# A change to a kernel

A Trainium2 kernel in Tile. Each change is traced through the code before it is run; then its result is given, and at the end why.

## The inputs

From the reference program:

~~~python
kernel_name = 'mk_adj_seq_d2_adj_512_3ed22e'
def setup_inputs(seed: int = 0):
    np.random.seed(seed)
    _w = jnp.asarray
    def _rec_inputs():
        import jax
        import jax.numpy as jnp
        _gk = jax.random.key(seed)
        x = 7.22e-05 + 1 * jax.random.normal(jax.random.fold_in(_gk, 1), (64, 256, 512), jnp.float32)
        _a = jax.random.bernoulli(jax.random.fold_in(_gk, 2), 0.03125, (64, 256, 256))
        _a = jnp.logical_or(_a, jnp.swapaxes(_a, -1, -2))
        _a = jnp.logical_or(_a, jnp.eye(256, dtype=bool))
        _af = _a.astype(jnp.float32)
        adj = _af
        return x, adj
    x, adj = _rec_inputs()
    def _L0_gnn_setup():
        import jax, jax.numpy as jnp
        import numpy as np
        BS, N, H = (8, 2048, 512)
        NEG_INF = -1000000000.0
        LEAKY_SLOPE = 0.01
        key = jax.random.key(seed)
        ks = jax.random.split(key, 8)
        feats = jax.random.normal(ks[0], (BS, N, H), dtype=jnp.float32)
        adj = jax.random.randint(ks[1], (BS, N, N), 0, 2).astype(jnp.float32)
        adj = jnp.maximum(adj, jnp.eye(N, dtype=jnp.float32)[None])
        s = 1.0 / np.sqrt(H)
        return {'feats': feats, 'adj_mat': adj, 'fc_w': jax.random.normal(ks[2], (H, H), dtype=jnp.float32) * s, 'fc_b': jax.random.normal(ks[3], (H,), dtype=jnp.float32) * s, 'q_w': jax.random.normal(ks[4], (1, H), dtype=jnp.float32) * s, 'q_b': jax.random.normal(ks[5], (1,), dtype=jnp.float32) * s, 'k_w': jax.random.normal(ks[6], (1, H), dtype=jnp.float32) * s, 'k_b': jax.random.normal(ks[7], (1,), dtype=jnp.float32) * s}
    _L0_gnn_all = _L0_gnn_setup()
    _L0_gnn_in = {k: v for k, v in _L0_gnn_all.items() if k in ('fc_w', 'fc_b', 'q_w', 'q_b', 'k_w', 'k_b', )}
    del _L0_gnn_all
    def _L1_gnn_setup():
        import jax, jax.numpy as jnp
        import numpy as np
        NUM_HEADS = 8
        EPS = 1e-09
        key = jax.random.key(seed)
        ks = jax.random.split(key, 8)
        B, N, D = (2, 2048, 512)
        s = 1.0 / np.sqrt(D)
        x = jax.random.normal(ks[0], (B, N, D), dtype=jnp.float32)
        adjacency = jax.random.uniform(ks[1], (B, N, N), dtype=jnp.float32)
        W_q = jax.random.normal(ks[2], (D, D), dtype=jnp.float32) * s
        W_k = jax.random.normal(ks[3], (D, D), dtype=jnp.float32) * s
        W_v = jax.random.normal(ks[4], (D, D), dtype=jnp.float32) * s
        b_q = jnp.zeros((D,), jnp.float32)
        b_k = jnp.zeros((D,), jnp.float32)
        b_v = jnp.zeros((D,), jnp.float32)
        w_g = jax.random.normal(ks[5], (2 * D,), dtype=jnp.float32) * (1.0 / np.sqrt(2 * D))
        b_g = jnp.zeros((), jnp.float32)
        return {'x': x, 'adjacency': adjacency, 'W_q': W_q, 'b_q': b_q, 'W_k': W_k, 'b_k': b_k, 'W_v': W_v, 'b_v': b_v, 'w_g': w_g, 'b_g': b_g}
    _L1_gnn_all = _L1_gnn_setup()
    _L1_gnn_in = {k: v for k, v in _L1_gnn_all.items() if k in ('W_q', 'b_q', 'W_k', 'b_k', 'W_v', 'b_v', 'w_g', 'b_g', )}
    del _L1_gnn_all
    return {
        "x": x,
        "adj": adj,
        "L0_gnn_fc_w": _L0_gnn_in["fc_w"],
        "L0_gnn_fc_b": _L0_gnn_in["fc_b"],
        "L0_gnn_q_w": _L0_gnn_in["q_w"],
        "L0_gnn_q_b": _L0_gnn_in["q_b"],
        "L0_gnn_k_w": _L0_gnn_in["k_w"],
        "L0_gnn_k_b": _L0_gnn_in["k_b"],
        "L1_gnn_W_q": _L1_gnn_in["W_q"],
        "L1_gnn_b_q": _L1_gnn_in["b_q"],
        "L1_gnn_W_k": _L1_gnn_in["W_k"],
        "L1_gnn_b_k": _L1_gnn_in["b_k"],
        "L1_gnn_W_v": _L1_gnn_in["W_v"],
        "L1_gnn_b_v": _L1_gnn_in["b_v"],
        "L1_gnn_w_g": _L1_gnn_in["w_g"],
        "L1_gnn_b_g": _L1_gnn_in["b_g"],
    }
~~~

## The kernel

This version passes the check below. Parts that the changes do not touch are left out, as marked.

~~~python
from contextlib import ExitStack
import concourse.bass as bass
import concourse.tile as tile
from concourse import act_sets
from concourse import mybir
from concourse.bass import ts
from concourse.masks import make_identity
from concourse._compat import with_exitstack
F32 = mybir.dt.float32
I32 = mybir.dt.int32
AF = mybir.ActivationFunctionType
ALU = mybir.AluOpType
AX = mybir.AxisListType
ENGINES = {getattr(mybir.EngineType, e) for e in ("PE", "DVE", "Activation", "Pool", "SP")}
P = 128
LOWEST = -3.4028234663852886e38
R_LOW, R_HIGH = 1e-20, 1e25
@with_exitstack
def kernel_body(
    ctx: ExitStack,
    tc: tile.TileContext,
    x: bass.AP,
# ... lines 23 to 38 left out
):
    nc = tc.nc
    NB, N, D = x.shape
    NH = 8
    HD = D // NH
    B = 32
    RS = P // 4
    NC = D // P
    TPG = N // P
    GP = 2
    T = GP * TPG
    TOK = GP * N
    NG = NB // GP
    SCALE = 1.0 / HD**0.5
    HALF = D // 2
    xf = x.rearrange("b n d -> (b n) d")
    af = adj.rearrange("b n m -> (b n) m")
    of = out.rearrange("b n d -> (b n) d")
    const = ctx.enter_context(tc.tile_pool(name="const", bufs=1))
    both = [i for i, a in enumerate(act_sets.SETS) if a.name == "natural_log_exp_and_others"]
# ... lines 59 to 63 left out
    ident = const.tile([P, P], F32, tag="ident", name="ident")
    make_identity(nc, ident)
    eps = const.tile([P, 1], F32, tag="eps", name="eps")
    nc.gpsimd.memset(eps, 1e-9)
    def column(src, tag, pool=const, q=nc.sync):
        t = pool.tile([P, NC], F32, tag=tag, name=tag)
        q.dma_start(t, src.rearrange("(c p) -> p c", p=P))
        return t
    def row(src, tag, pool=const):
        n = src.shape[0]
        t = pool.tile([P, n], F32, tag=tag, name=tag)
        nc.sync.dma_start(t, src.unsqueeze(0).to_broadcast([P, n]))
        return t
    def weights(src, tag, pool):
        t = pool.tile([P, NC, D], F32, tag=tag, name=tag)
        nc.sync.dma_start(t, src.rearrange("(c p) d -> p c d", p=P))
        return t
    def transposed_weights(w, pool, psum, copy):
        t = pool.tile([P, NC, D], F32, tag="fcT", name="fcT")
        for hc in range(NC):
            pt = psum.tile([P, 512], F32, tag="bank", name=f"pfc_{hc}")
            for oc in range(NC):
                nc.tensor.transpose(pt[:, ts(oc, P)], w[:, oc, ts(hc, P)], ident)
            copy(t[:, hc, :], pt)
        return t
    wk_row = const.tile([P, D], F32, tag="wk_row", name="wk_row")
    wq_row = const.tile([P, D], F32, tag="wq_row", name="wq_row")
    kqc = const.tile([P, 1], F32, tag="kqc", name="kqc")
    NR = 8
    recip0 = const.tile([P, NG, T], F32, tag="recip0", name="recip0")
    recip1 = const.tile([P, NR, GP, 2, N // B], F32, tag="recip1", name="recip1")
    def fast():
        main = ExitStack()
        with main:
            one = main.enter_context(tc.tile_pool(name="one", bufs=1))
            wts = main.enter_context(tc.tile_pool(name="wts", bufs=1))
            two = main.enter_context(tc.tile_pool(name="two", bufs=2))
            four = main.enter_context(tc.tile_pool(name="four", bufs=4))
            six = main.enter_context(tc.tile_pool(name="six", bufs=6))
            ps = main.enter_context(
                tc.tile_pool(name="ps", bufs=4, space=bass.MemoryType.PSUM)
            )
            psc = main.enter_context(
                tc.tile_pool(name="psc", bufs=2, space=bass.MemoryType.PSUM)
            )
            def bank(name):
                return ps.tile([P, 512], F32, tag="bank", name=name)
            def pair(name):
                return psc.tile([P, 2, 512], F32, tag="pair", name=name)
            dram = main.enter_context(
                tc.tile_pool(name="dram", bufs=2, space=bass.MemoryType.DRAM)
            )
            drams = main.enter_context(
                tc.tile_pool(name="drams", bufs=4, space=bass.MemoryType.DRAM)
            )
            def load_adj(g):
                a_sb = one.tile([P, TPG, GP * N // B, B], F32, tag="adj", name=f"adj_{g}")
                src = af[ts(g, TOK), :].rearrange(
                    "(b r) (j q c) -> q r j b c", r=B, q=P // B, c=B
                )
                for q in range(P // B):
                    nc.sync.dma_start(a_sb[q * B : (q + 1) * B], src[q])
                return a_sb
            def load_x(g):
                x_sb = one.tile([P, T, D], F32, tag="x", name=f"x_{g}")
                nc.sync.dma_start(x_sb, xf[ts(g, TOK), :].rearrange("(t p) d -> p t d", p=P))
                return x_sb
            ones = const.tile([P, 2, RS], F32, tag="ones", name="ones")
# ... lines 132 to 134 left out
            fc_nat = one.tile([P, T, D], F32, tag="xT", name="fc_nat")
            for c in range(NC):
                nc.scalar.dma_start(fc_nat[:, c, :], fc_w[ts(c, P), :])
            def rows_of_chunks(vectors, name, tag):
                t = one.tile([NC * len(vectors), P], F32, tag=tag, name=name)
                for n, v in enumerate(vectors):
                    nc.sync.dma_start(t[n * NC : (n + 1) * NC, :], v.rearrange("(c p) -> c p", p=P))
                return t
# ... lines 143 to 147 left out
            cols_0 = const.tile([P, 3 * NC], F32, tag="cols_0", name="cols_0")
            cols_1 = const.tile([P, 2 * NC], F32, tag="cols_1", name="cols_1")
            qw_col, kw_col, fcb_col = (cols_0[:, ts(n, NC)] for n in range(3))
            bq_col, bv_col = (cols_1[:, ts(n, NC)] for n in range(2))
            def columns(rows, cols, name):
                n = rows.shape[0]
                pt = bank(name)
                nc.tensor.transpose(pt[:, 0:n], rows, ident[0:n, 0:n])
                nc.vector.tensor_copy(cols, pt[:, 0:n])
# ... lines 157 to 161 left out
            def rows_of_x():
                pq, pk = bank("pq_row"), bank("pk_row")
                for oc in range(NC):
                    for p, col in ((pq, qw_col), (pk, kw_col)):
                        nc.tensor.matmul(
                            p, lhsT=col[:, oc : oc + 1].to_broadcast([P, P]), rhs=fc_nat[:, oc, :],
                            start=(oc == 0), stop=(oc == NC - 1),
                        )
                nc.scalar.copy(wq_row, pq)
                nc.scalar.copy(wk_row, pk)
            def constant():
                both = two.tile([P, NC], F32, tag="c", name="qk_col")
                part = two.tile([P, 2, T], F32, tag="kq", name="qk_fcb")
                nc.vector.tensor_tensor(both, qw_col, kw_col, ALU.add)
                nc.vector.tensor_tensor(both, both, fcb_col, ALU.mult)
                nc.vector.tensor_reduce(part[:, 0, 0:1], both, AX.X, ALU.add)
                pk = bank("pk")
                nc.tensor.matmul(
                    pk[:, 0:1], lhsT=part[:, 0, 0:1].to_broadcast([P, P]), rhs=ones[:, 0, 0:1],
                    start=True, stop=True,
                )
                return lambda: nc.vector.scalar_tensor_tensor(
                    kqc, pk[:, 0:1], qb, kb, ALU.add, ALU.add
                )
            def constants_of_projections():
# ... lines 187 to 195 left out
                rows = one.tile([P, HALF], F32, tag="st", name="pc_rows")
                nc.scalar.copy(rows, pc)
                def add():
                    pt = bank("pct")
                    for m in range(2):
                        nc.tensor.transpose(pt[:, ts(m, P)], rows[:, ts(m, P)], ident)
                    cols = pt[:, 0 : 2 * P].rearrange("p (m n r) -> p n m r", m=2, r=RS)
                    for n, col in enumerate((bq_col, bq_col, bv_col, bv_col)):
                        half = col[:, ts(n % 2, 2)]
                        nc.vector.tensor_tensor(half, half, cols[:, n, :, 0], ALU.add)
                    nc.vector.tensor_tensor(bv_col, bv_col, fcb_col, ALU.add)
                return add
            def block(w, r, c):
                return w[:, 2 * r : 2 * r + 2, c * HALF : (c + 1) * HALF]
            def blocks_of_weights(w, name):
                a11, a12, a21, a22 = (block(w, f, o) for o, f in ((0, 0), (0, 1), (1, 0), (1, 1)))
                s = wts.tile([P, 3, 2, HALF], F32, tag=f"{name}_s", name=f"{name}_s")
                a_w[name] = {1: a11, 2: a12, 3: s[:, 2], 4: a22, 5: a21, 6: s[:, 0], 7: s[:, 1]}
                return [
                    lambda: nc.vector.tensor_tensor(s[:, 1], a11, a21, ALU.subtract),
                    lambda: nc.vector.tensor_tensor(a21, a21, a22, ALU.add),
                    lambda: nc.vector.tensor_tensor(s[:, 0], a21, a11, ALU.subtract),
                    lambda: nc.vector.tensor_tensor(s[:, 2], a12, s[:, 0], ALU.subtract),
                ]
            def blocks_of_tokens(xT, name):
                b11, b12, b21, b22 = (block(xT, f, k) for f, k in ((0, 0), (0, 1), (1, 0), (1, 1)))
                s = one.tile([P, 4, 2, N], F32, tag="tb", name=name)
                sums = ((b12, b11), (b22, s[:, 0]), (b22, b12), (b21, s[:, 1]))
                def issue(n):
                    nc.vector.tensor_tensor(s[:, n], *sums[n], ALU.subtract)
                return {1: b11, 2: b21, 3: b22, 4: s[:, 3], 5: s[:, 0], 6: s[:, 1], 7: s[:, 2]}, issue
            def blocks_of_x1(xp, name):
                def by_pieces(b):
                    return b.rearrange("p (a n m) -> p a n m", a=P // B, m=B)
                def by_chunks(b):
                    return b.rearrange("p (t c n) -> p c t n", t=TPG, c=2)
                def place(b):
                    return b.rearrange("p (n a m) -> p a n m", a=P // B, m=B)
                b11, b12, b21, b22 = (xp[:, f, k] for f, k in ((0, 0), (0, 1), (1, 0), (1, 1)))
                s = one.tile([P, 4, TPG * HALF], F32, tag="tb", name=name)
# ... lines 236 to 238 left out
                xc = one.tile([P, 3, TPG * HALF], F32, tag="xT", name=f"{name}_c")
                def issue(n):
                    nc.vector.tensor_tensor(t[n], *sums[n], ALU.subtract)
                def copy(n):
                    nc.scalar.copy(place(xc[:, n]), (given[0], given[2], given[3])[n])
                def moving(b):
                    return b.rearrange("p (a t c m) -> p c t a m", a=P // B, t=TPG, m=B)
# ... lines 246 to 250 left out
            class Product:
                def __init__(self, name, a, b, out, rows, bias=None):
                    self.name, self.a, self.b, self.out = name, a, b, out
                    self.rows, self.bias = rows, bias
# ... lines 255 to 269 left out
                def fresh(self, n):
                    dst = bank(f"{self.name}_{n}").rearrange("p (m k) -> p m k", m=2)
                    self.add(n, dst, True)
                    return dst
                def read(self, dst, src, o):
                    if self.bias is None:
                        nc.scalar.copy(dst, src)
                        return
                    for m in range(2):
                        nc.scalar.activation(
                            dst[:, m], src[:, m], AF.Identity,
                            bias=self.bias[:, 2 * o + m : 2 * o + m + 1],
                        )
                def keep(self, src, o, n):
                    s = four.tile([P, 2, HALF], F32, tag="s", name=f"{self.name}_s{n}")
                    self.read(s, src, o)
                    return s
                def sum(self, o, k, src, s):
                    nc.vector.tensor_tensor(self.out(o, k), src, s, ALU.add)
                def p1(self):
                    self.r = self.fresh(1)
                def keep_1(self):
                    self.s1 = self.keep(self.r, 0, 1)
                def p2(self):
                    self.r1 = self.fresh(2)
                def sum_00(self):
                    self.sum(0, 0, self.r1, self.s1)
                def p6(self):
                    self.add(6, self.r, False)
                    self.s2 = self.keep(self.r, 1, 2)
                def p7(self):
                    self.r2 = self.fresh(7)
                def p5(self):
                    self.add(5, self.r, False)
                    self.s4 = self.keep(self.r, 1, 4)
                def sum_11(self):
                    self.sum(1, 1, self.r2, self.s4)
                def p3(self):
                    self.add(3, self.r, False)
                    self.read(self.out(0, 1), self.r, 0)
                def p4(self):
                    self.add(4, self.r2, False)
                def sum_10(self):
                    self.sum(1, 0, self.r2, self.s2)
            class Mixed(Product):
                def __init__(self, name, a, b, out, r):
                    super().__init__(name, a, b, out, True)
                    self.recip = r
                def keep(self, src, o, n):
                    k = n // 4
                    s = four.tile([P, 2, HALF], F32, tag="s", name=f"{self.name}_s{n}")
                    for m in range(2):
                        nc.scalar.mul(s[:, m], src[:, m], self.recip[:, TPG * k + m : TPG * k + m + 1])
                    nc.gpsimd.tensor_tensor(s, s, self.out(o, k), ALU.add)
                    return s
                def sum(self, o, k, src, s):
                    dst = self.out(o, k)
                    for m in range(2):
                        nc.vector.scalar_tensor_tensor(
                            dst[:, m], src[:, m], self.recip[:, TPG * k + m : TPG * k + m + 1],
                            s[:, m], ALU.mult, ALU.add,
                        )
                def p3(self):
                    self.add(3, self.r, False)
                def sum_01(self):
                    self.sum(0, 1, self.r, self.out(0, 1))
            def dot_rows(src, w_row, init, dst, name):
                junk = one.tile([P, D], F32, tag="junk", name=name)
                nc.vector.tensor_tensor_reduce(
                    out=junk, in0=src, in1=w_row, scale=1.0, scalar=init,
                    op0=ALU.mult, op1=ALU.add, accum_out=dst,
                )
            class Group:
                def __init__(self, g):
                    self.g = g
                    self.kq = two.tile([P, 2, T], F32, tag="kq", name=f"kq_{g}")
                def load_adj(self):
                    self.a = load_adj(self.g)
                def load_x(self):
                    self.x = load_x(self.g)
                def dot_k(self, t):
                    dot_rows(
                        self.x[:, t, :], wk_row, kqc, self.kq[:, 0, t : t + 1], f"jk_{self.g}_{t}"
                    )
                def dot_q(self, t):
                    dot_rows(
                        self.x[:, t, :], wq_row, 0.0, self.kq[:, 1, t : t + 1], f"jq_{self.g}_{t}"
                    )
                def adjt(self):
                    g = self.g
                    self.am = two.tile([P, TPG, GP, N], F32, tag="am", name=f"am_{g}")
                    self.e0 = one.tile([P, TPG, GP, N], F32, tag="e0", name=f"e0_{g}")
                    flat = "p j g i -> p (j g i)"
                    am, e0 = self.am.rearrange(flat), self.e0.rearrange(flat)
                    nc.vector.transpose(am, self.a.rearrange("p j b c -> p (j b c)"))
                    nc.vector.tensor_scalar(e0, am, 1.0, 1e9, ALU.subtract, ALU.mult)
                def add_eps(self):
                    am = self.am.rearrange("p j g i -> p (j g i)")
                    nc.scalar.activation(am, am, AF.Identity, bias=eps)
                def queries(self):
                    pt = bank(f"qrow_{self.g}")
                    for t in range(T):
                        nc.tensor.transpose(
                            pt[:, ts(t, P)], self.kq[:, 1, t : t + 1].to_broadcast([P, P]),
                            ident,
                        )
                    self.qrow = one.tile([P, P, T], F32, tag="qrow", name=f"qrow_{self.g}")
                    nc.scalar.copy(self.qrow.rearrange("p n t -> p t n"), pt.rearrange("p (t n) -> p t n", t=T))
                def spread(self):
                    q = dram.tile([TOK], F32, tag="q", name=f"q_{self.g}")
                    nc.sync.dma_start(q.rearrange("(p t) -> p t", p=P), self.kq[:, 1, :])
                    self.qrow = one.tile([P, P, T], F32, tag="qrow", name=f"qrow_{self.g}")
                    nc.sync.dma_start(
                        self.qrow.rearrange("p n t -> p (n t)"),
                        q.unsqueeze(0).to_broadcast([P, TOK]),
                    )
                def weights(self, jc):
                    e = self.e0[:, jc].rearrange("p g i -> p (g i)")
                    for gr in range(GP):
                        t = gr * TPG + jc
                        eg = self.e0[:, jc, gr].rearrange("p (t n) -> p t n", t=TPG)
                        nc.vector.scalar_tensor_tensor(
                            eg, self.qrow[:, :, ts(gr, TPG)].rearrange("p n t -> p t n"),
                            self.kq[:, 0, t : t + 1], eg, ALU.add, ALU.add,
                        )
                    nc.vector.scalar_tensor_tensor(e, e, 0.01, e, ALU.mult, ALU.max)
                    nc.scalar.activation(e, e, AF.Exp)
                def sums(self):
                    sm = bank(f"sm0_{self.g}")[:, 0:P]
                    for jc in range(TPG):
                        for t in range(T):
                            gr, ic = divmod(t, TPG)
                            nc.tensor.matmul(
                                sm[ts(t, RS), :], lhsT=ones[:, 0, :], rhs=self.e0[:, jc, gr, ts(ic, P)],
                                start=(jc == 0), stop=(jc == TPG - 1), tile_position=(0, t * RS),
                            )
                    self.sms = one.tile([P, P], F32, tag="sms", name=f"sms_{self.g}")
                    nc.scalar.copy(self.sms, sm)
                def recip(self):
                    pt = bank(f"rc_{self.g}")[:, 0:P]
                    nc.tensor.transpose(pt, self.sms, ident)
                    nc.vector.reciprocal(
                        recip0[:, self.g, :], pt.rearrange("p (t r) -> p t r", t=T)[:, :, 0]
                    )
                def mix(self, c):
                    g = self.g
                    if c == 0:
                        def of_tokens(src):
                            return lambda o, k: src[
                                :, TPG * k : TPG * (k + 1), o * HALF : (o + 1) * HALF
                            ]
                        self.yT = one.tile([P, NC, TOK], F32, tag="xT", name=f"yT_{g}")
# ... lines 422 to 426 left out
                    for gr in range(GP):
                        for j in range(TPG):
# ... lines 429 to 433 left out
                            )
                    nc.scalar.copy(self.yT[:, c, :], y)
                def features_first(self):
                    g = self.g
                    xT = one.tile([P, NC, TOK], F32, tag="qT", name=f"xT_{g}")
                    fp = one.tile([P, T, D], F32, tag="v", name=f"fp_{g}")
                    for t in range(T):
# ... lines 441 to 445 left out
                        )
                    fcT = transposed_weights(fc_nat, wts, ps, nc.scalar.copy)
                    for t in range(T):
                        self.dot_q(t)
                    def product(t):
                        pp = bank(f"fp_{g}_{t}")
                        for c in range(NC):
                            nc.tensor.matmul(
                                pp, lhsT=xT[:, c, ts(t, P)], rhs=fcT[:, c, :],
                                start=(c == 0), stop=(c == NC - 1),
                            )
                        nc.scalar.copy(fp[:, t, :], pp)
                    product(0)
                    self.queries()
# ... lines 460 to 470 left out
                    for name, wt in (("k", wk_sb), ("q", wq_sb)):
                        for issue in blocks_of_weights(wt, name):
                            issue()
                    self.sums()
                    product(3)
                    add_constants()
                    self.recip()
                    self.begin()
                    sums = blocks_of_weights(wv_sb, "v") + blocks_of_weights(fcT, "fc")
                    for t in range(T):
                        gr, ic = divmod(t, TPG)
                        po = bank(f"x1p_{g}_{t}")
                        for j in range(TPG):
# ... lines 484 to 486 left out
                            )
                        for issue in sums[2 * t : 2 * t + 2]:
                            issue()
                        nc.vector.scalar_tensor_tensor(
# ... lines 491 to 496 left out
                def begin(self):
                    g = self.g
                    def to(dst):
                        return lambda o, k: block(dst, o, k)
                    def to_v(o, k):
                        return self.v[:, TPG * k : TPG * (k + 1), o * HALF : (o + 1) * HALF]
                    self.d = {}
                    self.x1T = one.tile([P, 2, GP, TPG * HALF], F32, tag="x1T", name=f"x1T_{g}")
                    self.c = two.tile([P, T], F32, tag="c", name=f"c_{g}")
                    self.qT = one.tile([P, NC, TOK], F32, tag="qT", name=f"qT_{g}")
                    self.kT = one.tile([P, NC, TOK], F32, tag="kT", name=f"kT_{g}")
                    self.v = one.tile([P, T, D], F32, tag="v", name=f"v_{g}")
                    b, c, self.xsum, self.copy = blocks_of_x1(self.x1T, f"t1b_{g}")
                    self.pv = Product(f"pv_{g}", "v", c, to_v, True)
                    self.pq = Product(f"pq_{g}", "q", b, to(self.qT), False, bq_col)
                    self.pk = Product(f"pk_{g}", "k", b, to(self.kT), False)
                def send(self, o, k):
                    x1 = self.x[:, TPG * k : TPG * (k + 1), o * HALF : (o + 1) * HALF]
                    xt = two.tile([P, TPG * HALF], F32, tag="xt", name=f"xt_{self.g}_{o}{k}")
                    nc.vector.transpose(
                        xt.rearrange("p (q n m) -> p n q m", q=P // B, m=B), x1
                    )
                    d = drams.tile([P, TPG * HALF], F32, tag="x1", name=f"xd_{self.g}_{o}{k}")
                    nc.sync.dma_start(d, xt)
                    self.d[o, k] = d
                def fetch_by_act(self, o, k):
                    self.fetch(o, k, nc.scalar)
                def fetch(self, o, k, queue=nc.sync):
                    src = self.d[o, k].rearrange("(a r) (q n) -> q r a n", r=B, q=P // B)
                    dst = self.x1T[:, o, k].rearrange("(q r) (a n) -> q r a n", r=B, a=P // B)
                    for q in range(P // B):
                        queue.dma_start(dst[q], src[q])
                def x1t(self, t):
                    pt = bank(f"x1Tp_{self.g}_{t}")
                    for c in range(NC):
                        nc.tensor.transpose(pt[:, ts(c, P)], self.x[:, t, ts(c, P)], ident)
                    for f in range(2):
                        x1T = self.x1T[:, f, t // TPG].rearrange(
                            "p (a t c m) -> p t c a m", a=P // B, t=TPG, m=B
                        )
                        nc.scalar.copy(
                            x1T[:, t % TPG],
                            pt[:, ts(f, HALF)].rearrange("p (c a m) -> p c a m", c=2, m=B),
                        )
                def keys(self, t):
                    dot_rows(
                        self.x[:, t, :], wgc_row, 0.0, self.c[:, t : t + 1], f"jc_{self.g}_{t}"
                    )
                def residual(self, gr):
                    self.xv = one.tile([P, NC, N], F32, tag="oTs", name=f"xv_{self.g}_{gr}")
                    for c in range(NC):
                        nc.scalar.activation(
                            self.xv[:, c].rearrange("p (t a m) -> p t a m", t=TPG, m=B),
                            self.x1T[:, c // 2, gr].rearrange(
                                "p (a t c m) -> p c t a m", a=P // B, t=TPG, m=B
                            )[:, c % 2],
                            AF.Identity,
                            bias=bv_col[:, c : c + 1],
                        )
                def turn_residual(self, gr):
                    if gr == 0:
                        self.xb = {}
                    self.xb[gr] = two.tile([P, NC * N], F32, tag="xb", name=f"xb_{self.g}_{gr}")
                    nc.vector.transpose(self.xb[gr], self.xv.rearrange("p c i -> p (c i)"))
                def scores(self, u):
# ... lines 562 to 564 left out
                    for jc in range(TPG):
# ... lines 566 to 577 left out
                        if g == NG - 1 and u == 3:
                            if jc == 0:
                                last = one.tile([P, 2, 2, 2, N], F32, tag="x", name="e_last")
                            e = last[:, jc]
                        else:
                            e = six.tile([P, 2, 2, N], F32, tag="e", name=f"e_{g}_{u}_{jc}")
                        nc.scalar.activation(e, sc, AF.Exp, bias=self.c[:, t : t + 1], scale=SCALE)
                        self.e[u, jc] = e
                def factor(self, u, jc):
                    ef = self.e[u, jc].rearrange("p a b i -> p (a b) i")
                    nc.vector.tensor_tensor(
                        ef, ef,
                        self.am[:, jc, u // 2, :].unsqueeze(1).to_broadcast([P, 4, N]), ALU.mult,
                    )
                def both(self, u):
                    self.esum[u] = two.tile([P, 2, 2, N], F32, tag="es", name=f"es_{self.g}_{u}")
                    nc.vector.tensor_tensor(self.esum[u], self.e[u, 0], self.e[u, 1], ALU.add)
                def attend(self, gr):
                    g = self.g
                    self.oTs[gr] = one.tile([P, 2, 512], F32, tag="oTs", name=f"oTs_{g}_{gr}")
                    for hg in range(2):
                        po = bank(f"oT_{g}_{gr}_{hg}")
                        oT = po.rearrange("p (r i) -> p r i", r=2)
                        for pr in range(2):
                            for jc in range(TPG):
                                for par in range(2):
# ... lines 604 to 610 left out
                                    )
                        nc.scalar.copy(self.oTs[gr][:, hg, :], po)
                def sums_1(self, gr):
                    g = self.g
# ... lines 615 to 623 left out
                    self.sms1[gr] = one.tile([P, N], F32, tag="sms1", name=f"sms1_{g}_{gr}")
                    nc.scalar.copy(self.sms1[gr], sm)
                def sums_of_e(self, gr):
                    g = self.g
                    sm = bank(f"sm_{g}_{gr}")[:, 0:N]
                    for hg in range(2):
                        for jc in range(TPG):
                            for n in range(4):
                                nc.tensor.matmul(
                                    sm[ts(n, RS), :], lhsT=ones[:, hg, :],
                                    rhs=self.e[2 * gr + hg, jc][:, n // 2, n % 2, :],
                                    start=(hg == 0 and jc == 0), stop=(hg == 1 and jc == TPG - 1),
                                    tile_position=(0, n * RS), skip_group_check=True,
                                )
                    self.sms1[gr] = one.tile([P, N], F32, tag="sms1", name=f"sms1_{g}_{gr}")
                    nc.scalar.copy(self.sms1[gr], sm)
                def turn(self, gr):
                    g = self.g
                    self.osb = two.tile([P, NC * N], F32, tag="osb", name=f"osb_{g}_{gr}")
                    nc.vector.transpose(self.osb, self.oTs[gr].rearrange("p a i -> p (a i)"))
                def ratios_r(self, gr):
                    g, nb = self.g, N // B
                    rc = recip1[:, g % NR, gr]
                    nc.vector.reciprocal(rc, self.st.rearrange("p (b c) -> p c b", c=B)[:, 0:2, :])
                    rs = two.tile([P, 2, 2, nb], F32, tag="rs", name=f"rs_{g}_{gr}")
                    nc.vector.tensor_copy(rs, rc.unsqueeze(2).to_broadcast([P, 2, 2, nb]))
                    for q in range(4):
                        m = q ^ 1
                        nc.vector.tensor_copy(
                            rs[q * B : (q + 1) * B, :, m % 2, :], rc[m * B : (m + 1) * B]
                        )
                    self.rs = rs
                def divide(self, gr):
                    nb, rs = N // B, self.rs
                    blocks = self.osb.rearrange("p (m c) -> p m c", c=B)
                    nc.vector.tensor_tensor(
                        blocks, blocks,
                        rs.rearrange("p a n b -> p (a n b)").unsqueeze(2).to_broadcast(
                            [P, NC * nb, B]
                        ), ALU.mult,
                    )
                def complete(self, gr):
                    nc.vector.tensor_tensor(self.osb, self.osb, self.xb[gr], ALU.add)
                def ratios_t(self, gr):
                    self.st = one.tile([P, N], F32, tag="st", name=f"st_{self.g}_{gr}")
                    nc.vector.transpose(self.st, self.sms1[gr])
                def finish(self, gr):
                    g, nb = self.g, N // B
                    self.osb = two.tile([P, NC * N], F32, tag="osb", name=f"osb_{g}_{gr}")
                    for hg in range(2):
# ... lines 674 to 682 left out
                        nc.vector.tensor_tensor(o, o, self.xb[gr][:, ts(hg, 512)], ALU.add)
                    self.store(gr, 3 * (nc.scalar,) + (nc.sync,))
                def store(self, gr, queues=4 * (nc.sync,)):
                    dst = of[ts(self.g * GP + gr, N), :].rearrange(
                        "(b r) (n q c) -> q r n b c", r=B, q=P // B, c=B
                    )
                    src = self.osb.rearrange("p (n b c) -> p n b c", n=NC, c=B)
                    for q in range(P // B):
                        queues[q].dma_start(dst[q], src[q * B : (q + 1) * B])
            def in_range(lo, hi, name):
                n0, n1 = (hi - lo) * T, (hi - lo) * T * NH
                ok = two.tile([P, n0 + n1], F32, tag="es", name=f"ok_{name}")
                for src, a, b in ((recip0[:, lo:hi].rearrange("p g t -> p (g t)"), 0, n0),
                                  (recip1[:, lo % NR : lo % NR + hi - lo].rearrange(
                                      "p g a h b -> p (g a h b)"), n0, n0 + n1)):
                    nc.vector.tensor_scalar(ok[:, a:b], src, R_LOW, None, ALU.is_ge)
                    nc.vector.scalar_tensor_tensor(
                        ok[:, a:b], src, R_HIGH, ok[:, a:b], ALU.is_le, ALU.mult
                    )
                okp = const.tile([P, 1], F32, tag=f"okp_{name}", name=f"okp_{name}")
                nc.vector.tensor_reduce(okp, ok, AX.X, ALU.min)
                if "all" in checked:
                    nc.vector.tensor_tensor(okp, okp, checked["all"], ALU.min)
                checked["all"] = okp
            def attention_and_layer_0(A, F, X):
                A("pv.sum_11 scores:0 pv.p3 pv.p4 factor:0:0 factor:0:1 pv.sum_10 both:0")
                A("scores:1")
                F("mix:0 mix:1")
                A("factor:1:0 factor:1:1 both:1")
                F("ysum:0 mix:2 mix:3")
                A("scores:2 attend:0 sums_1:0")
                F("sums ysum:1 ysum:2 ysum:3")
                A("factor:2:0 factor:2:1 turn:0 ratios_t:0")
                F("pf.p1 recip pf.keep_1 pf.p2 pf.p6")
                A("both:2")
                F("pf.sum_00 begin send:0:0 fetch:0:0 pf.p7 pf.p5")
                A("ratios_r:0 divide:0 complete:0 scores:3")
                F("pf.sum_11 send:1:1 pf.p3 pf.sum_01 send:0:1")
                A("factor:3:0 factor:3:1")
                F("pq.p1 pq.keep_1 fetch_by_act:1:1 fetch:0:1 pf.p4")
                A("both:3")
                F("pf.sum_10 send:1:0 fetch:1:0")
                A("attend:1 sums_1:1")
                F("pk.p1 pk.keep_1")
            def check_ranges():
                in_range(NG - NR // 2, NG, "last")
                pk = bank("pok")
                nc.tensor.transpose(pk[0:1, 0:P], checked["all"], ident)
                def flag_ready():
                    oks = one.tile([1, 2], F32, tag="oks", name="oks")
                    nc.vector.tensor_reduce(oks[:, 0:1], pk[0:1, 0:P], AX.X, ALU.min)
                    nc.vector.tensor_copy(flag, oks[:, 0:1])
                return flag_ready
            checked = {}
            def step(a, f, n):
                def of(group):
                    def issue(pieces):
                        for piece in pieces.split():
                            name, *args = piece.split(":")
                            if group is None:
                                continue
                            target = group
                            if "." in name:
                                part, name = name.split(".")
                                target = getattr(group, part)
                            getattr(target, name)(*map(int, args))
                    return issue
                A, F, X = of(a), of(f), of(n)
                X("load_adj")
                if a is not None:
                    attention_and_layer_0(A, F, X)
                else:
                    f.features_first()
                    F("pq.p1 pq.keep_1 pk.p1 pk.keep_1")
                F("xsum:0 xsum:1 xsum:2 pq.p6 keys:2 keys:3 keys:0 keys:1")
                X("load_x")
                A("store:0")
                F("pq.p7 xsum:3")
                A("turn:1 ratios_t:1")
                F("pq.p2 pq.sum_00 pq.p5 pk.p2")
                A("ratios_r:1")
                F("pq.sum_11 copy:0 pq.p3 copy:1 copy:2")
                A("divide:1")
                F("pk.sum_00 pq.p4")
                A("complete:1 store:1")
                X("dot_q:0")
                F("pq.sum_10")
                X("dot_q:1 dot_q:2 dot_q:3 spread adjt")
                F("pk.p6 pk.p7 pk.p5 residual:0")
                X("dot_k:0 dot_k:1")
                F("pk.sum_11")
                X("dot_k:2 dot_k:3")
                F("turn_residual:0 pv.p1 pv.keep_1 pk.p3 residual:1 pk.p4 pk.sum_10")
                F("turn_residual:1")
                if n is None:
                    F("pv.p2 scores:0 pv.p6 pv.sum_00 factor:0:0 factor:0:1 scores:1 both:0 pv.p7")
                    F("factor:1:0 factor:1:1 both:1 scores:2 pv.p5 sums_1:0 scores:3 pv.sum_11")
                    F("ratios_t:0 ratios_r:0 factor:2:0 factor:2:1 pv.p3 pv.p4 factor:3:0 pv.sum_10")
                    F("factor:3:1 attend:0 turn:0 divide:0 complete:0 store:0 sums_of_e:1 attend:1")
                    F("ratios_t:1 ratios_r:1 finish:1")
                    check_ranges()()
                    return
                X("add_eps")
                F("pv.p2 pv.p6 pv.sum_00 pv.p7 pv.p5")
                X("weights:0 weights:1")
            with tc.manual_schedule(engines=ENGINES):
# ... lines 789 to 793 left out
                columns(rows_0, cols_0, "cols_0")
                rows_of_x()
                k_constant = constant()
                a, a_w = None, {}
                for g in range(NG):
                    n = Group(g + 1) if g + 1 < NG else None
                    step(a, f, n)
                    if a is not None and g < NG - 1 and (g % NR == 0 or g == NG - NR // 2):
                        lo = (g - 1) // NR * NR
                        in_range(lo, g, f"{g}")
                    a, f = f, n
    def general(pool):
        w = dict(
            fcb_row=row(fc_b, "fcb_row", pool), bv_row=row(b_v, "bv_row", pool),
# ... lines 808 to 815 left out
        with tc.tile_pool(name="gwps", bufs=2, space=bass.MemoryType.PSUM) as wps:
            fcT = transposed_weights(fc_nat, pool, wps, nc.vector.tensor_copy)
        with tc.For_i(0, NG, 1) as g, ExitStack() as stack:
            one = stack.enter_context(tc.tile_pool(name="gone", bufs=1))
            ps = stack.enter_context(
                tc.tile_pool(name="gps", bufs=4, space=bass.MemoryType.PSUM)
            )
            def bank(name):
                return ps.tile([P, 512], F32, tag="gbank", name=name)
            def tile_of(shape, name):
                return one.tile([P, *shape], F32, tag=name, name=name)
# ... lines 827 to 831 left out
            def transposed(src, name):
                dst = tile_of([NC, TOK], name)
                for c in range(NC):
                    pt = bank(f"{name}p{c}")
                    for t in range(T):
                        nc.tensor.transpose(pt[:, ts(t, P)], src[:, t, ts(c, P)], ident)
                    nc.vector.tensor_copy(dst[:, c, :], pt)
                return dst
            def product(dst, lhsT, rhs):
                for c in range(NC):
                    nc.tensor.matmul(
                        dst, lhsT=lhsT(c), rhs=rhs(c), start=(c == 0), stop=(c == NC - 1)
                    )
            def dots(src, w_row, init, name):
                dst = tile_of([T], name)
                for t in range(T):
                    junk = tile_of([D], "gjunk")
                    nc.vector.tensor_tensor_reduce(
                        out=junk, in0=src[:, t, :], in1=w_row, scale=1.0, scalar=init,
                        op0=ALU.mult, op1=ALU.add, accum_out=dst[:, t : t + 1],
                    )
                return dst
            def as_row(col, name):
                pt = bank(f"{name}p")
                for t in range(T):
                    nc.tensor.transpose(
                        pt[:, ts(t, P)], col[:, t : t + 1].to_broadcast([P, P]), ident
                    )
                dst = tile_of([TOK], name)
                nc.vector.tensor_copy(dst, pt)
                return dst
            def softmax(e, sums):
                mx = tile_of([1], "gmx")
                nc.vector.tensor_reduce(mx, e, AX.X, ALU.max, negate=True)
                nc.scalar.activation(e, e, AF.Exp, bias=mx, accum_out=sums)
            xT = transposed(x_sb, "gxT")
            kcol = dots(x_sb, wk_row, kqc, "gk")
# ... lines 869 to 875 left out
            for t in range(T):
                pf = bank(f"gpf{t}")
                product(pf, lambda c: xT[:, c, ts(t, P)], lambda c: fcT[:, c, :])
                nc.vector.tensor_tensor(fpg[:, t, :], pf, w["fcb_row"], ALU.add)
                e = e0[:, t, :]
                nc.vector.scalar_tensor_tensor(
# ... lines 882 to 932 left out
            for t in range(T):
                j0 = (t // TPG) * TPG
                for h in range(NH):
# ... lines 936 to 960 left out
                    )
            nc.sync.dma_start(of[tok, :].rearrange("(t p) d -> p t d", p=P), og)
    flag = const.tile([1, 1], I32, tag="flag", name="flag")
    fast()
    fine = nc.values_load(flag[0:1, 0:1], min_val=0, max_val=1,
                          skip_runtime_bounds_check_because="it is a product of comparisons")
    with tc.If(fine == 0):
        with tc.tile_pool(name="gw", bufs=1) as pool:
            general(pool)
_INS = [
# ... lines 971 to 975 left out
_OUTS = [((64, 256, 512), "float32")]
def kernel(**inputs):
# ... lines 978 to 984 left out
    for name in _INS:
# ... lines 986 to 989 left out
        args.append(nc.dram_tensor(f"in_{name}_dram", a.shape, _mybir.dt.from_np(a.dtype), kind="ExternalInput").ap())
    for i, (shape, dtype) in enumerate(_OUTS):
        dt = _mybir.dt.from_np(_np.dtype(dtype))
        args.append(nc.dram_tensor(f"out_{i}_dram", shape, dt, kind="ExternalOutput").ap())
# ... lines 994 to 999 left out
~~~

## The check

Each version is built for the chip and then run in the instruction-level simulator with its race detector on. The run must end, and the outputs must be finite and agree with the reference within bounds. A version can fail by a data race, a semaphore race, a deadlock, NaN or inf, wrong values, a read of memory that it has not written, or a refusal by the build. The simulator fills memory that was never written with NaN and refuses most reads of bytes that still belong to an earlier tile. Tile gives a tile its slot at its first write; tiles of one tag take their slots in the order in which the code first writes them, while other ready work may be reordered; a deadlock over slots is found when the kernel is built. The race detector takes semaphore waits and drains, with what follows from them, as order. Queue order serves between TensorE's matmuls and transposes, except in the row-tile case below; on another engine it does not order a compute instruction's write after an earlier compute instruction's read, whatever the distance. It also counts as data races, when nothing orders them, two engines on one PSUM bank and 32-partition quadrant, reads included; two matmuls from different row tiles of one tiling mode into one bank and quadrant; and two Pool instructions in which different Q7 cores both read or both write the same 16 partitions, the cores being counted from each operand's start partition. A wait on an engine's compute instruction covers its earlier compute instructions. Most reads of SBUF or PSUM bytes last written under another tensor's name are refused, padding included.

## Change 1, to the kernel above

~~~diff
--- before.py
+++ after.py
@@ -691,7 +691,7 @@
                         queues[q].dma_start(dst[q], src[q * B : (q + 1) * B])
             def in_range(lo, hi, name):
                 n0, n1 = (hi - lo) * T, (hi - lo) * T * NH
-                ok = two.tile([P, n0 + n1], F32, tag="es", name=f"ok_{name}")
+                ok = one.tile([P, n0 + n1], F32, tag="junk", name=f"ok_{name}")
                 for src, a, b in ((recip0[:, lo:hi].rearrange("p g t -> p (g t)"), 0, n0),
                                   (recip1[:, lo % NR : lo % NR + hi - lo].rearrange(
                                       "p g a h b -> p (g a h b)"), n0, n0 + n1)):
@@ -704,25 +704,28 @@
                 if "all" in checked:
                     nc.vector.tensor_tensor(okp, okp, checked["all"], ALU.min)
                 checked["all"] = okp
-            def attention_and_layer_0(A, F, X):
-                A("pv.sum_11 scores:0 pv.p3 pv.p4 factor:0:0 factor:0:1 pv.sum_10 both:0")
-                A("scores:1")
-                F("mix:0 mix:1")
-                A("factor:1:0 factor:1:1 both:1")
-                F("ysum:0 mix:2 mix:3")
-                A("scores:2 attend:0 sums_1:0")
-                F("sums ysum:1 ysum:2 ysum:3")
-                A("factor:2:0 factor:2:1 turn:0 ratios_t:0")
-                F("pf.p1 recip pf.keep_1 pf.p2 pf.p6")
-                A("both:2")
-                F("pf.sum_00 begin send:0:0 fetch:0:0 pf.p7 pf.p5")
-                A("ratios_r:0 divide:0 complete:0 scores:3")
-                F("pf.sum_11 send:1:1 pf.p3 pf.sum_01 send:0:1")
-                A("factor:3:0 factor:3:1")
-                F("pq.p1 pq.keep_1 fetch_by_act:1:1 fetch:0:1 pf.p4")
-                A("both:3")
-                F("pf.sum_10 send:1:0 fetch:1:0")
-                A("attend:1 sums_1:1")
+            def attention_and_layer_0(D, A, F, X, check):
+                A("pv.sum_11 scores:0")
+                F("sums")
+                A("scores:1 pv.p3 pv.p4 factor:0:0 factor:0:1 both:0 factor:1:0 pv.sum_10")
+                A("factor:1:1 both:1")
+                D("ratios_r:1")
+                check()
+                F("mix:0 mix:1 ysum:0 recip")
+                D("divide:1")
+                A("residual:1")
+                F("mix:2 mix:3 ysum:1 ysum:2 ysum:3")
+                D("complete:1 store:1")
+                F("pf.p1 pf.keep_1 pf.p2 pf.p6 pf.sum_00 begin send:0:0 fetch:0:0")
+                A("turn_residual:1")
+                F("pf.p7 pf.p5")
+                A("scores:2 attend:0 sums_1:0 scores:3 factor:2:0 factor:2:1")
+                F("pf.sum_11 send:1:1 fetch:1:1")
+                A("both:2 turn:0 ratios_t:0 factor:3:0")
+                F("pf.p3 pf.sum_01 send:0:1 fetch:0:1")
+                A("factor:3:1 both:3")
+                F("pq.p1 pq.keep_1 pf.p4 pf.sum_10 send:1:0 fetch:1:0")
+                A("attend:1 sums_1:1 ratios_r:0 divide:0")
                 F("pk.p1 pk.keep_1")
             def check_ranges():
                 in_range(NG - NR // 2, NG, "last")
@@ -734,7 +737,7 @@
                     nc.vector.tensor_copy(flag, oks[:, 0:1])
                 return flag_ready
             checked = {}
-            def step(a, f, n):
+            def step(d, a, f, n, check):
                 def of(group):
                     def issue(pieces):
                         for piece in pieces.split():
@@ -747,24 +750,19 @@
                                 target = getattr(group, part)
                             getattr(target, name)(*map(int, args))
                     return issue
-                A, F, X = of(a), of(f), of(n)
+                D, A, F, X = of(d), of(a), of(f), of(n)
                 X("load_adj")
                 if a is not None:
-                    attention_and_layer_0(A, F, X)
+                    attention_and_layer_0(D, A, F, X, check)
                 else:
                     f.features_first()
                     F("pq.p1 pq.keep_1 pk.p1 pk.keep_1")
                 F("xsum:0 xsum:1 xsum:2 pq.p6 keys:2 keys:3 keys:0 keys:1")
                 X("load_x")
-                A("store:0")
+                A("complete:0 store:0")
                 F("pq.p7 xsum:3")
                 A("turn:1 ratios_t:1")
-                F("pq.p2 pq.sum_00 pq.p5 pk.p2")
-                A("ratios_r:1")
-                F("pq.sum_11 copy:0 pq.p3 copy:1 copy:2")
-                A("divide:1")
-                F("pk.sum_00 pq.p4")
-                A("complete:1 store:1")
+                F("pq.p2 pq.sum_00 pq.p5 pk.p2 pq.sum_11 copy:0 pq.p3 copy:1 copy:2 pk.sum_00 pq.p4")
                 X("dot_q:0")
                 F("pq.sum_10")
                 X("dot_q:1 dot_q:2 dot_q:3 spread adjt")
@@ -772,9 +770,10 @@
                 X("dot_k:0 dot_k:1")
                 F("pk.sum_11")
                 X("dot_k:2 dot_k:3")
-                F("turn_residual:0 pv.p1 pv.keep_1 pk.p3 residual:1 pk.p4 pk.sum_10")
-                F("turn_residual:1")
+                F("turn_residual:0 pv.p1 pv.keep_1 pk.p3 pk.p4 pk.sum_10")
                 if n is None:
+                    A("ratios_r:1 divide:1 complete:1 store:1")
+                    F("residual:1 turn_residual:1")
                     F("pv.p2 scores:0 pv.p6 pv.sum_00 factor:0:0 factor:0:1 scores:1 both:0 pv.p7")
                     F("factor:1:0 factor:1:1 both:1 scores:2 pv.p5 sums_1:0 scores:3 pv.sum_11")
                     F("ratios_t:0 ratios_r:0 factor:2:0 factor:2:1 pv.p3 pv.p4 factor:3:0 pv.sum_10")
@@ -794,14 +793,14 @@
                 columns(rows_0, cols_0, "cols_0")
                 rows_of_x()
                 k_constant = constant()
-                a, a_w = None, {}
+                d, a, a_w = None, None, {}
                 for g in range(NG):
                     n = Group(g + 1) if g + 1 < NG else None
-                    step(a, f, n)
-                    if a is not None and g < NG - 1 and (g % NR == 0 or g == NG - NR // 2):
-                        lo = (g - 1) // NR * NR
-                        in_range(lo, g, f"{g}")
-                    a, f = f, n
+                    def check():
+                        if d is not None and (d.g % NR == NR - 1 or d.g == NG - NR // 2 - 1):
+                            in_range(d.g // NR * NR, d.g + 1, f"{d.g}")
+                    step(d, a, f, n, check)
+                    d, a, f = a, f, n
     def general(pool):
         w = dict(
             fcb_row=row(fc_b, "fcb_row", pool), bv_row=row(b_v, "bv_row", pool),
~~~

### Trace

1. The diff, hunk by hunk.
- Hunk 1: `ok` moves from pool `two`, tag "es", to pool `one`, tag "junk" (one slot).
- Hunk 2: `attention_and_layer_0` is reordered and gains `D` and `check`. `residual:1` (tag "oTs", pool `one`) and `turn_residual:1` (tag "xb", pool `two`) now run for `A`. `ratios_r:1 divide:1 complete:1 store:1` run for `D`. `F("begin")` (tags "x1T", "c", "qT", "kT", "v", "tb", "xT") moves ahead of `attend:0`. The six-slot tag "e", the four-slot "bank" and the four-slot "s" are used in a new order.
- Hunk 3: `step` takes `d` and `check`.
- Hunk 4: `complete:0` joins `store:0`; the graph-1 tail of `A` leaves.
- Hunk 5: `residual:1 turn_residual:1` leave the common path; the last step does them and the tail of `A`.
- Hunk 6: the loop carries `d, a, f`; the range check is keyed on `d.g`.

2. Constants: NG = 32, T = 4, TPG = 2. In step g, f = g, a = g-1, d = g-2. Left out: add, attend, blocks_of_x1, constants_of_projections, features_first, finish, kernel, mix, scores, sums_1, and these are not guessed at.

3. `self.osb` is one attribute per group, assigned in `turn`: `self.osb = two.tile([P, NC * N], F32, tag="osb", ...)`. `divide`, `complete` and `store` all use `self.osb`. For a group as `A`: turn:0, divide:0, `A("complete:0 store:0")`, then `A("turn:1 ratios_t:1")`. As `D` in the next step: divide:1, complete:1, store:1. Does any graph-0 piece see the graph-1 tile? No: `complete:0 store:0` is traced before `turn:1`. Slots: osb(d,1) is read last by `D("complete:1 store:1")`, osb(a,0) is written at `turn:0` later; two slots suffice.

4. `self.st` (tag "st", one slot). st(a,0) is written by `ratios_t:0` and read by `ratios_r:0` in `A("attend:1 sums_1:1 ratios_r:0 divide:0")`; st(a,1) is written after that. st(a,1) is read by `D("ratios_r:1")` early in the next step, ahead of that step's `ratios_t:0`. `self.rs` is set by each `ratios_r` and used by the next `divide` of the same group. Each tile's reader precedes the next writer.

5. Tag "oTs", one slot, shared by `xv` and `oTs`. Order in a middle step: xv(a,1) written by `residual:1`, read by `turn_residual:1`; oTs(a,0) by `attend:0`, read by `turn:0`; oTs(a,1) by `attend:1`, read by `turn:1`; xv(f,0) by `residual:0`, read by `turn_residual:0`. `A("turn_residual:1")` stands before `A("scores:2 attend:0 ...")`, which closes the question.

6. Tag "x1T", one slot. `A("residual:1")` reads `self.x1T[:, c // 2, gr]` of a. The first write of f's x1T is `fetch:0:0`, traced after it. `residual:1` needs only the "oTs" slot, freed by `turn_residual:0` of the previous step, so no cycle forms. In step 1, a = 0 has x1T from `features_first` and `x1t`.

7. Tag "xb", two slots. On entering a middle step xb(d,1) and xb(a,0) are live. `D("complete:1 store:1")` reads xb(d,1) last; `A("turn_residual:1")` then writes xb(a,1). `complete:0` frees xb(a,0) before `F("turn_residual:0")` writes xb(f,0). In step 31: xb(30,1), xb(31,0) live, `A("ratios_r:1 divide:1 complete:1 store:1")` frees the first before `F("residual:1 turn_residual:1")`. Never three live.

8. Tag "e", six slots; `scores:u` writes two tiles, except g = 31, u = 3. e[u,jc] is read by factor, both and `attend:(u//2)`, and in the last step also by `sums_of_e:1`. scores:0, 1, 2 fill six slots. `A("scores:2 attend:0 sums_1:0 scores:3 ...")` places `attend:0` ahead of `scores:3`, releasing e[0,·] and e[1,·]; their factor and both pieces ran earlier. Tag "es": esum0 and esum1 are read by `sums_1:0`, before both:2 and both:3. `ok` has left this tag, which matters because `check()` now falls while esum0 and esum1 are both live.

9. `begin` before `attend:0`: does f's q, k or v take a slot still read by a? Slots are given at first write. `self.qT` of f is first written by `pq.sum_00`, kT by `pk.sum_00`, v by `pv.sum_00`, all after `scores:3` and `attend:1`. Tag "c" has two slots, and c(f) is written by `keys`, after a's scores.

10. Tags "xT" and "tb", one slot each. pv of a reads xc ("xT") and the t1b sums ("tb"). The last pv products are `pv.p3 pv.p4`, traced before `mix:0`, whose `nc.scalar.copy(self.yT[:, c, :], y)` first writes yT, and before `ysum:0`. `ysum:0` after mix:0 and mix:1 matches its operands: block f = 0 is chunks 0 and 1. ysum:1 to 3 follow mix:2 and mix:3. f's t1b is first written at `xsum:0`, after `pf.p4`.

11. Tag "bank", four slots, counted in trace order on the manual schedule.
- Entry: pv.r and pv.r2 live (2). `sums` takes a third, freed by its ScalarE copy. p3 frees r, `pv.sum_10` frees r2.
- mix:0, mix:1, `recip`, mix:2, mix:3: each bank is read at once.
- pf.p1 (r), p2 (r1), p6, sum_00 frees r1; p7 (r2): 2 live.
- `attend:0` takes two banks in turn, each copied out; `sums_1:0` one more. Peak 3 to 4, each freed by a ScalarE copy that depends on nothing later.
- `pf.sum_01` frees r; pq.p1 takes one; `pf.sum_10` frees r2. attend:1 and sums_1:1 run with 1 held; pk.p1 makes 2.
- Afterwards: pq.p7 (3), pq.p2 (4), pq.sum_00 frees, pk.p2 (4), pq.p3 frees pq.r, pk.sum_00 frees. No fifth request falls before a release.

12. Tag "s", four slots. Entry holds pv s2 and s4, freed by sum_11 and sum_10. pf: s1 (freed at sum_00), s2, s4 (freed at sum_11), pq s1, then sum_10 frees s2, pk s1. Later pq s2, sum_00 frees s1, pq s4: 3 live at most.

13. `sms`: `F("sums")` reads e0 of f, written by `X("weights:0 weights:1")` in the previous step; `recip` follows and precedes `pf.keep_1`, the first reader of `recip0`. "sms1": sms1(a,0) is read by `ratios_t:0` before `sums_1:1` writes. Tag "x1" is in DRAM; each fetch follows its send, and `pq.p1` needs only block (0,0), fetched earlier. `fetch:1:1` now issues from `nc.sync`, a plain copy that the Trainium skill, DMA: Bandwidth & Descriptors, assigns to SP or ACT alike.

14. The range check. It fires for d.g = 7, 15, 23 and 27 (NG - 4 - 1), at steps 9, 17, 25, 29; d.g reaches only 29. For d.g = 7 it reads `recip1[:, 0:8]`, both graphs. `D("ratios_r:1")` writes `recip1[:, 7, 1]` directly before `check()`. Slot 0 is overwritten by group 8's `ratios_r:0`, later in the same step, a write after read on one tile that Tile tracks. For 27: lo = 24, slots 0 to 3, groups 24 to 27 complete. The last check covers 28 to 31, slots 4 to 7, after group 30's tail and group 31's `ratios_r:1`. Group 29's tail runs as `D` in step 31. `recip0[:, 0:8]` is written by then.

15. `ok` is [P, 32 + 256] = 288 floats, within junk's 512, so no space grows. It is written whole by two `tensor_scalar` calls before `tensor_reduce`; junk tiles have no reader, and all users are VectorE instructions in trace order.

16. Every group stores both graphs: graph 1 of groups 0 to 29 through `D`, of 30 through the last step, of 31 through `finish:1`. No slot cycle, unwritten read or misdirected attribute was found. The riskiest new access is `A("turn_residual:1")` taking an "xb" slot, closed by `D("complete:1 store:1")` standing before it. The forecast is a pass.

Verdict before the run: it passes the check (chance of passing: 85 in 100).

### Result

The version passed the check. It also gave the right result on a Trainium2 chip.

## Why change 1 passed

A near version deadlocked:

~~~text
DeadlockException: Deadlock detected!
Tile ok_7_4638 (needed by I-4639, InstTensorScalarPtr from kernel.py::698) is waiting for a slot of tag 'es' of pool 'two' (bufs=2); all of that tag's slots are held by es_8_0_4624, es_8_1_4629.
If the tiles on a line above must be live at the same time, raise bufs= for their tag or give some of them another tag.
  line 993, in kernel: with _tile.TileContext(nc) as tc:
~~~

From that version to this one:

~~~diff
--- before.py
+++ after.py
@@ -692,5 +692,5 @@
             def in_range(lo, hi, name):
                 n0, n1 = (hi - lo) * T, (hi - lo) * T * NH
-                ok = two.tile([P, n0 + n1], F32, tag="es", name=f"ok_{name}")
+                ok = one.tile([P, n0 + n1], F32, tag="junk", name=f"ok_{name}")
                 for src, a, b in ((recip0[:, lo:hi].rearrange("p g t -> p (g t)"), 0, n0),
                                   (recip1[:, lo % NR : lo % NR + hi - lo].rearrange(
~~~

The most fragile place is the new position of `check()`. It now stands after `A("factor:1:1 both:1")` and `D("ratios_r:1")`, and before `sums_1:0`. At that point `both:0` and `both:1` have filled both slots of tag "es" in pool `two`.

The near version kept `ok = two.tile([P, n0 + n1], F32, tag="es", ...)`. In step 9, with d.g = 7 and a.g = 8, `ok_7` asked for a third slot while `es_8_0` and `es_8_1` held both, as the message states. Their reader, likely the left-out `sums_1:0`, is traced after `check()` under `tc.manual_schedule`, behind VectorE work queued after `ok`, so no slot frees. The build found this, and no program was made.

The rule comes from the message and the code: a tag holds no more live tiles than `bufs`. In the original kernel the same "es" line was safe because `in_range` ran after `step` returned, behind `sums_1:1`, or at the end of the last step, behind `sums_1:0`; these left-out methods likely hold the last reads of the `esum` tiles.

The line that keeps this version right is `ok = one.tile([P, n0 + n1], F32, tag="junk", ...)`. A junk tile from `dot_rows` has no reader, so its one slot is free at `check()`. `ok` is read by `tensor_reduce` before the next `keys`, and its 288 floats at most fit the 512 of the slot.

The trace in hindsight. Steps 8 and 15 decided it: `check()` falls while esum0 and esum1 are live, and "junk" has a free slot of sufficient size. Step 16 named the "xb" slot as the riskiest access; the near version points to the tag of `ok`, which step 8 had closed.

Steps 6 (x1T in `features_first`), 8 (readers in `attend` and `sums_1`), 10 (operands of `ysum`), 11 (banks in `mix` and `sums_1`, none counted for `scores`) and 13 (operands of `pq.p1`) rested on left-out lines. The pass settles those slot counts and reads.

To carry over. When a manually scheduled Tile kernel moves a helper call to another point of the step, count the live tiles of each tag the helper allocates from at the new point against `bufs`, and check that enough slots are left: a live tile whose last reader is traced after the call still holds its slot.
